# A change to a kernel

A Trainium2 kernel in raw Bass. Each change is traced through the code before it is run; then its result is given, and at the end why.

## The inputs

From the reference program:

~~~python
kernel_name = 'mk_hybrid_d1_jaxref_r8_18f616'
~~~

The reference program's inputs, by name, type and shape:

~~~text
L0_attn_a_x: float32 [16, 256, 128]
L0_attn_a_c_attn_w: float32 [384, 128]
L0_attn_a_c_attn_b: float32 [384]
L0_attn_a_q2l_w: float32 [32, 8]
L0_attn_a_q2l_b: float32 [32]
L0_attn_a_kv2l_w: float32 [32, 8]
L0_attn_a_kv2l_b: float32 [32]
L0_attn_a_l2o_w: float32 [8, 32]
L0_attn_a_l2o_b: float32 [8]
L0_attn_a_wqk_w: float32 [32, 32]
L0_attn_a_wqk_b: float32 [32]
L0_attn_a_cproj_w: float32 [128, 128]
L0_attn_a_cproj_b: float32 [128]
L0_attn_b_Wq: float32 [128, 128]
L0_attn_b_bq: float32 [128]
L0_attn_b_Wk: float32 [128, 128]
L0_attn_b_bk: float32 [128]
L0_attn_b_Wv: float32 [128, 128]
L0_attn_b_bv: float32 [128]
L0_attn_b_Wo: float32 [128, 128]
L0_attn_b_bo: float32 [128]
L0_ffn_gate_w: float32 [128, 8]
L0_ffn_gate_b: float32 [8]
L0_ffn_w1: float32 [8, 128, 512]
L0_ffn_b1: float32 [8, 512]
L0_ffn_w2: float32 [8, 512, 128]
L0_ffn_b2: float32 [8, 128]
~~~

## The kernel

This version passes the check below. Parts that the changes do not touch are left out, as marked.

~~~python
from contextlib import ExitStack
import itertools
import numpy as np
import concourse.bass as bass
from concourse import mybir
F32 = mybir.dt.float32
F32R = mybir.dt.float32r
BF16 = mybir.dt.bfloat16
F16 = mybir.dt.float16
I32 = mybir.dt.int32
ALU = mybir.AluOpType
ACT = mybir.ActivationFunctionType
AX = mybir.AxisListType.X
P = 128
B, S, D = 16, 256, 128
T = B * S
NT = T // P
H, HD, L = 16, 8, 32
G = 4
CH = 512
NCH = T // CH
CT = CH // P
UNITS = 8
E, F = 8, 512
FT = F // P
ROWS = 256
RB = ROWS // P
TILES = 2 * T // ROWS + E - 1
BLOCKS = TILES * RB
NH = NT // 2
EARLY = -(-(2 * NH * P - E * (ROWS - 1)) // ROWS)
FIRST_DONE = 2 * NH * P // ROWS + E - 1
# ... lines 33 to 39 stand in the diff
_at = 0
for _name, _n in (("ident", P), ("cos", S), ("sin", S), ("block_no", BLOCKS), ("token_no", NH), ("prefer", E),
# ... lines 42 to 76 left out
class Order:
    def __init__(self, eng, sem):
        self.eng, self.sem, self.base, self.n = eng, sem, 0, 0
    def did(self, ins):
        self.n += 1
        return ins.then_inc(self.sem, 1)
    def settle(self):
        self.eng.wait_ge(self.sem, self.n + self.base)
    def then(self, ins):
        self.did(ins)
        self.settle()
# ... lines 88 to 97 left out
def number(steps):
    last, freed, kinds, same = {}, {True: 0, False: 0}, {}, {}
# ... lines 100 to 102 left out
        s.freed = freed[s.by_act]
        s.before = last.get(s.bank)
# ... lines 105 to 110 left out
def extras(units, bank, by_act):
    return [Step({units[0]: "rank", units[1]: "table"}[unit], 0, 0, bank, by_act) if unit in units else None for unit in range(NCH * UNITS)]
class PlanA:
    ROUTE = 44
# ... lines 115 to 118 left out
    def __init__(self):
        self.prologue = [Step(k, g, 0, bank) for k, g, bank in self.FIRST]
        self.project, self.second, self.close = [], [], []
        for unit in range(NCH * UNITS):
            c, u = divmod(unit, UNITS)
            ahead, g = divmod(unit // 2 + 2, G)
            self.project.append(Step("key" if u % 2 else "query", g, ahead, 7) if ahead < NCH else None)
            near, g = divmod(unit // 2 + 1, G)
            self.second.append(Step("query2", g, near, 7) if u % 2 == 0 and near < NCH else None)
# ... lines 128 to 134 stand in the diff
    def find(self, kind, g, c):
        return self.at[kind, g, c]
def statistics_a(unit):
    c, u = divmod(unit, UNITS)
# ... lines 139 to 152 left out
class Plan:
    FIRST = [("prep", 0, 7), ("query", 0, 6), ("key", 0, 5), ("query", 1, 7), ("key", 1, 6), ("value", 0, 4)]
    EARLY = [("query", 0), ("key", 0), ("query", 1), ("key", 1), ("query", 2), ("key", 2), ("query", 3), ("key", 3)]
    LATE = [("turn", 0, -1), ("turn", 1, -1), ("value", 0, 1), ("gate_t", 0, -2), ("out_t", 0, -1), ("out", 0, -1), ("gate", 0, -2), ("prep", 0, 2)]
    FIRST_EARLY = [("query", 2, 0), ("query", 3, 0), None, ("query", 0, 1), ("query", 1, 1), ("query", 2, 1), ("query", 3, 1), ("value", 0, 1)]
# ... lines 158 to 164 stand in the diff
        for unit in range(NCH * UNITS):
            c, u = divmod(unit, UNITS)
            early, late = ((*self.EARLY[u], 1), self.LATE[u]) if c else (self.FIRST_EARLY[u], self.FIRST_LATE[u])
            if unit == NCH * UNITS - 1:
                late = ("turn", 0, 0)
# ... lines 170 to 176 stand in the diff
    def find(self, kind, g, c):
        return self.at[kind, g, c]
def norm_b(c):
    return c + 1 if c < 3 else 2 * c - 2
# ... lines 181 to 185 left out
        return (2, range(2 * u, 2 * u + 2)) if u < 4 else (3, range(2 * u - 8, 2 * u - 6))
    return (c + 3, range(u, u + 1)) if c + 3 < NCH else None
# ... lines 188 to 200 stand in the diff
        return c - 2, gate_norm_b(c - 2), (range(0, 1), range(1, 2), range(2, 4))[u], 1
    return None
# ... lines 203 to 209 stand in the diff
CLOSING = ("turn", "out_t", "out", "gate_t", "gate")
def results_at(i):
    k = 2 * (i - RESULTS_AT)
    return (k // (2 * CT), range(k % (2 * CT), k % (2 * CT) + 2)) if 0 <= k < RESULTS else None
def program(nc, x, c_attn_w, c_attn_b, q2l_w, q2l_b, kv2l_w, kv2l_b, l2o_w, l2o_b, wqk_w, wqk_b, cproj_w, cproj_b,
# ... lines 215 to 220 left out
    with ExitStack() as ctx:
        def sb(name, shape, dt=F32, scope=ctx):
            return scope.enter_context(nc.sbuf_tensor(name, shape, dt))
        def sem(name):
            return ctx.enter_context(nc.semaphore(name))
        X = sb("X", [P, NT, D])
        C = sb("C", [P, KEPT_W])
        ident = C[:, _COLS["ident"][0]:_COLS["ident"][1]]
        def con(name, rows=P):
            at, end = _COLS[name]
            return C[0:rows, at:end] if end <= KEPT_W else C_prep[0:rows, at - KEPT_W:end - KEPT_W]
        ident_b = sb("ident_b", [P, P], BF16)
        causal_b = sb("causal_b", [P, P], BF16)
        before_b = sb("before_b", [P, P], BF16)
        ones_b = sb("ones_b", [P, P], BF16)
        W1 = sb("W1", [P, E * F])
        W2 = sb("W2", [P, E * FT * D])
        gate = sb("gate", [P, E])
# ... lines 239 to 252 left out
        for name in "ab":
            layers[name] = dict(
                hi=[sb(f"{name}_proj{m}_hi", [P, H * L], F32R) for m in range(2)],
                lo=[sb(f"{name}_proj{m}_lo", [P, H * L], F32R) for m in range(2)],
# ... lines 257 to 260 left out
        wqk_blk = sb("wqk_blk", [P, P])
# ... lines 262 to 269 stand in the diff
        count = sb("count", [P, 2, E])
        count_i = sb("count_i", [P, 2, E], I32)
        tiles_of, tiles_to, tiles_from = (sb(name, [P, 3, E]) for name in ("tiles_of", "tiles_to", "tiles_from"))
        zeros = sb("zeros", [P, 3 * E])
# ... lines 274 to 281 stand in the diff
        emap_f = sb("emap_f", [1, TILES, 3 * E])
        emap_s = sb("emap_s", [1, 4, TILES])
        expert_of = sb("expert_of", [1, TILES], I32)
# ... lines 285 to 313 left out
        first_hot, second_hot = sb("first_hot", [P, NT, E]), sb("second_hot", [P, NT, E])
# ... lines 315 to 322 stand in the diff
            x_lo = sb("x_lo", [P, 2, CH], F32R, att)
# ... lines 324 to 346 left out
        with ExitStack() as moe:
# ... lines 348 to 350 left out
            w1_hi = sb("w1_hi", [P, 2, F], F32R, moe)
# ... lines 352 to 359 left out
        first_loaded = sem("first_loaded")
# ... lines 361 to 367 left out
        experts_loaded = sem("experts_loaded")
# ... lines 369 to 372 left out
        dve_own = sem("dve_own")
        att_sems = {n: {k: sem(f"{n}_{k}") for k in (
            "w_ready", "freed_act", "freed_dve", "hi_ready", "queries_ready", "keys_ready", "s_ready", "max_ready", "mt_ready",
            "st_ready", "exp_done", "masked", "pv_ready", "o_copied", "ln_ready", "var_ready", "rstd_ready", "root_ready", "biased")} for n in "ab"}
        att_sems["a"].update({k: sem(f"a_{k}") for k in (
            "mt_copied", "queries_swapped", "keys_swapped", "straight_ready", "queries_roped", "keys_roped", "key_hi_ready", "query_hi_ready")})
# ... lines 379 to 385 stand in the diff
        attended = {n: sem(f"attended_{n}") for n in "ab"}
        stored = sem("stored")
        block = ctx.enter_context(nc.Block())
        N_FIRST, N_WEIGHTS, N_REST = 9, 3, 12
        @block.sync
        def _(sp):
# ... lines 392 to 395 left out
            with nc.allow_non_contiguous_dma(reason="small transposed weights"):
                for dst, src in small:
                    sp.dma_start(dst, src).then_inc(first_loaded, 16)
                sp.dma_start(l2o_row[:, :], l2o_b.rearrange("(a o) -> a o", a=1)).then_inc(weights_loaded, 16)
                sp.dma_start(b3[:, :], c_attn_b.rearrange("(s p) -> p s", p=P)).then_inc(weights_loaded, 16)
            for dst, src in ((cp[:, :], cproj_w), (layers["a"]["out_b"][:, :], cproj_b.partition_broadcast(P)),
                             (layers["b"]["out_b"][:, :], bo.partition_broadcast(P)), (layers["b"]["v_bias"][:, :], bv.partition_broadcast(P))):
                sp.dma_start(dst, src).then_inc(rest_loaded, 16)
            sp.dma_start(X[:, CT:2 * CT, :], x_tiles[:, CT:2 * CT, :]).then_inc(x1_loaded, 16)
            sp.dma_start(X[:, 2 * CT:NT, :], x_tiles[:, 2 * CT:NT, :]).then_inc(x2_loaded, 16)
# ... lines 406 to 409 left out
            for n, e_ in (("a", "1"), ("b", "2")):
                m, me = att_sems[n], moe_sems[e_]
# ... lines 412 to 427 left out
        def _(pool):
            nc.gpsimd.memset(neg_half[:, :], -0.5).then_inc(constant_ready, 1)
            pool.wait_ge(constant_ready, 1)
            def root(m, nth, which=0):
                pool.wait_ge(m["var_ready"], nth)
                nc.gpsimd.tensor_tensor(rstd[:, which, :], var_eps[:, which, :], neg_half[:, :], ALU.pow).then_inc(m["root_ready"], 1)
                pool.wait_ge(m["root_ready"], nth)
                nc.gpsimd.tensor_tensor(shift[:, which, :], neg_mean[:, which, :], rstd[:, which, :], ALU.mult).then_inc(m["rstd_ready"], 1)
# ... lines 436 to 444 left out
            def attention_a():
                m, w, plan = att_sems["a"], layers["a"], PlanA()
                two = lambda ap: ap.rearrange("p (b s) -> p b s", b=2)
                turned = [0]
# ... lines 449 to 454 left out
                def end_rope(s):
# ... lines 456 to 458 left out
                    dst = k_w[:, :] if which else q_rope[:, s.g % 2, :]
# ... lines 460 to 518 left out
            def experts(n):
                m = moe_sems[n]
                att = "a" if n == "1" else "b"
                pool.wait_ge(m["slots_ready"], 1)
                pool.wait_ge(kept[att][0], 16 * 4)
                for i in range(TILES):
                    if i == EARLY:
                        pool.wait_ge(m["slots_ready"], 2)
                        pool.wait_ge(kept[att][1], 16 * 4)
                    if i >= 4:
                        pool.wait_ge(m["turned"], i - 3)
                    for b_ in range(RB):
                        k = i * RB + b_
                        nc.gpsimd.indirect_dma_start(
                            out=xg[:, i % 4, b_, :], out_offset=None, in_=normed if i >= EARLY else normed[0:NH * P, :],
                            in_offset=bass.IndirectOffsetOnAxis(ap=source[:, k:k + 1], axis=0)).then_inc(m[f"row{i % 4}"], 16)
                    if results_at(i):
                        if i == RESULTS_AT:
                            for r in range(4):
                                pool.wait_ge(m[f"stored{r}"], 16 * len(range(r, FIRST_DONE, 4)))
# ... lines 539 to 544 stand in the diff
            pool.wait_ge(const_loaded, 16)
            pool.wait_ge(rest_loaded, 16 * N_REST)
            pairs = lambda ap, p2: ap.rearrange("p (a s j d) -> p a s j d", a=2, j=G, s=2)[:, p2, :, :, :]
            turned_pairs = lambda ap, p2: ap.rearrange("p (a j s d) -> p a s j d", a=2, j=G, s=2)[:, p2, :, :, :]
# ... lines 549 to 554 stand in the diff
            experts("2")
            for c in range(RESULTS // (2 * CT), NCH):
                gather_results("2", c)
        @block.vector
        def _(dve):
            own = Order(dve, dve_own)
            v = nc.vector
            def tile_statistics(c, tiles, which=0):
                for t in tiles:
                    own.did(v.bn_stats(stats[:, which, t, :], X[:, c * CT + t, :]))
            def end_statistics(m, which=0):
                own.settle()
                for t in range(CT):
                    own.did(v.bn_aggr(mv[:, which, t, :], stats[:, which, t, :]))
                own.settle()
                v.tensor_scalar(neg_mean[:, which, :].unsqueeze(2), mv[:, which, :, 0:1], -1.0, None, ALU.mult)
                v.tensor_scalar(var_eps[:, which, :].unsqueeze(2), mv[:, which, :, 1:2], EPS, None, ALU.add).then_inc(m["var_ready"], 1)
            def statistics(m, c, which=0):
                tile_statistics(c, range(CT), which)
                end_statistics(m, which)
# ... lines 575 to 645 left out
            def halves_b():
                for k in range(2):
                    halves(lb["hi"][k][:, :], lb["lo"][k][:, :], pad[k][:, :, :].rearrange("p h l -> p (h l)"))
                own.then(v.tensor_tensor(bqk_all[:, :, :, :].rearrange("p m g j -> p (m g) j"), bqk_turned[:, :].rearrange("p (m j) -> p m j", j=G),
                                         con("group_mask").unsqueeze(1).broadcast_to([P, 2 * G, G]), ALU.mult))
                own.then(v.tensor_reduce(lb["bias"][:, :, :], bqk_all[:, :, :, :], AX, ALU.add))
                own.did(v.tensor_scalar(lb["bias"][:, 0, :], lb["bias"][:, 0, :], float(HD) ** -0.5, None, ALU.mult))
# ... lines 653 to 659 stand in the diff
                at = bank[s.bank]
                if s.kind == "prep":
                    dve.wait_ge(m["hi_ready"], s.c + 1)
                    v.tensor_tensor(x_lo[:, s.c % 2, :], at, x_hi[:, s.c % 2, :].bitcast(F32), ALU.subtract).then_inc(m["freed_dve"], 1)
                elif s.kind == "value":
                    dve.wait_ge(m["w_ready"], s.made)
                    heads = lambda ap: ap.rearrange("p (p2 s2 j d) -> p p2 s2 j d", p2=2, s2=2, j=G)
                    for p2 in range(2):
                        for s2 in range(2):
                            ins = v.tensor_tensor(
# ... lines 670 to 672 left out
                    ins.then_inc(m["freed_dve"], 1)
                elif s.kind == "query":
                    dve.wait_ge(m["queries_minus"], s.stacked)
                    v.scalar_tensor_tensor(qs[:, s.c % 2, s.g, :, :].rearrange("p b s -> p (b s)"), at, w["bias"][:, 0, s.g:s.g + 1],
                                           minus[:, 0, :].bitcast(F32), ALU.add, ALU.add).then_inc(m["freed_dve"], 1)
# ... lines 678 to 693 left out
                    v.tensor_tensor(xs, at, xs, ALU.add).then_inc(m["freed_dve"], 1)
# ... lines 695 to 721 left out
            def choose(part, lo, hi, me):
# ... lines 723 to 733 left out
                if part == 3:
                    own.then(v.tensor_tensor(chosen_b[:, at, :], first_hot[:, at, :], second_hot[:, at, :], ALU.add))
                    own.then(v.tensor_tensor(gap[:, at], top[1][:, at], top[0][:, at], ALU.subtract))
                    if hi % NH == 0:
                        v.memset(mark[:, 0:1], 0.0).then_inc(me["mask_ready"], 1)
                        v.memset(mark[:, 1:2], 0.0).then_inc(me["gap_ready"], 1)
            def weigh(h, me):
                at = slice(h * NH, (h + 1) * NH)
                dve.wait_ge(me["exp_ready"], h + 1)
                own.then(v.tensor_scalar(exp_sum[:, at], gap_exp[:, at], 1.0, None, ALU.add))
# ... lines 744 to 760 stand in the diff
                own.then(v.tensor_tensor(tiles_from[:, 0:n, :], tiles_to[:, 0:n, :], tiles_of[:, 0:n, :], ALU.subtract))
# ... lines 762 to 784 left out
            def lanes(h):
                at = slice(h * NH, (h + 1) * NH)
                own.then(v.tensor_copy(slot_of[:, :].rearrange("p (k t) -> p k t", k=2)[:, :, at], slot_f[:, :, at]))
                own.then(v.tensor_scalar(block_i[:, :, at], slot_of[:, :].rearrange("p (k t) -> p k t", k=2)[:, :, at], P.bit_length() - 1, None,
# ... lines 789 to 804 stand in the diff
                v.tensor_copy(source[:, 0:blocks], table2[:, 0, 0:blocks]).then_inc(me["slots_ready"], 1)
            def sources(me, at):
                own.did(v.tensor_scalar(table2[:, 0, :], at, 0.0, float(NH * P), ALU.is_gt, ALU.mult))
                own.then(v.tensor_copy(table2[:, 1, :], at))
                v.memset(mark[:, 2:3], 0.0).then_inc(me["table_copied"], 1)
# ... lines 810 to 812 left out
                v.tensor_copy(source[:, EARLY * RB:], table2[:, 1, EARLY * RB:]).then_inc(me["slots_ready"], 1)
            def early_experts():
                own.then(v.tensor_tensor(emap_f[:, 0:EARLY, 0:E], con("block_no", 1)[:, 0:EARLY].unsqueeze(2).broadcast_to([1, EARLY, E]),
                                         tiles_to[0:1, full, :].unsqueeze(1).broadcast_to([1, EARLY, E]), ALU.is_ge))
                own.then(v.tensor_reduce(emap_s[:, 0, 0:EARLY], emap_f[:, 0:EARLY, 0:E], AX, ALU.add))
                own.then(v.tensor_scalar(emap_s[:, 1, 0:EARLY], emap_s[:, 0, 0:EARLY], float(E - 1), None, ALU.min))
                own.then(v.tensor_copy(expert_of[:, 0:EARLY], emap_s[:, 1, 0:EARLY]))
            def late_experts():
                n, at = TILES - EARLY, slice(EARLY, TILES)
                every = tiles_to[0:1, :, :].rearrange("p s e -> p (s e)")
                own.then(v.tensor_tensor(emap_f[:, at, :], con("block_no", 1)[:, at].unsqueeze(2).broadcast_to([1, n, 3 * E]),
                                         every.unsqueeze(1).broadcast_to([1, n, 3 * E]), ALU.is_ge))
                own.then(v.tensor_reduce(emap_s[:, 0, at], emap_f[:, at, :], AX, ALU.add))
                for k in (1, 2):
                    own.did(v.tensor_scalar(emap_s[:, k, at], emap_s[:, 0, at], float(k * E), -float(E), ALU.is_ge, ALU.mult))
                own.settle()
                for k in (1, 2):
                    own.then(v.tensor_tensor(emap_s[:, 0, at], emap_s[:, 0, at], emap_s[:, k, at], ALU.add))
                own.then(v.tensor_scalar(emap_s[:, 3, at], emap_s[:, 0, at], float(E - 1), None, ALU.min))
                own.then(v.tensor_copy(expert_of[:, at], emap_s[:, 3, at]))
            def route_first(m, w, me, plan, unit):
                d = unit - plan.ROUTE
# ... lines 835 to 856 stand in the diff
                gates = 0
                for s in plan.epilogue:
                    closing(m, w, s, n == "a")
                    if s.kind == "out":
                        dve.wait_ge(m["freed_dve"], s.freed)
                        statistics(m, NCH - 1, 1 if n == "b" else 0)
                    if s.kind == "gate":
                        dve.wait_ge(m["freed_dve"], s.freed)
# ... lines 865 to 869 left out
            def attention_a():
                m, w, plan = att_sems["a"], layers["a"], PlanA()
                def swap(s):
                    which = 0 if s.kind == "query" else 1
                    dve.wait_ge(m["freed_act"], s.freed)
# ... lines 875 to 919 left out
            def attention_b():
# ... lines 921 to 931 left out
                for unit in range(NCH * UNITS):
# ... lines 933 to 944 left out
                        closing(m, w, plan.late[unit], False)
# ... lines 946 to 955 stand in the diff
                            tile_statistics(3, range(3))
                    else:
                        if u == 3 and c + 2 < NCH:
                            end_statistics(m)
                        if adds_at(unit) and rows[0] % 2:
                            dve.wait_ge(moe_sems["1"]["got_used"], chunk * 2 * CT + rows[0] + 1)
                            tile_statistics(chunk, range(rows[0] // 2, rows[0] // 2 + 1))
                        if u == 6:
                            dve.wait_ge(m["freed_dve"], plan.find("out", 0, c - 1).freed)
# ... lines 965 to 969 left out
            def experts(n):
# ... lines 971 to 973 left out
                def split_rows(i):
                    r = i % 4
                    dve.wait_ge(m["turned_hi"], i + 1)
# ... lines 977 to 987 stand in the diff
                    if i >= 4:
                        dve.wait_ge(m[f"stored{r}"], 16 * (i // 4))
                    dve.wait_ge(m["down_ready"], i + 1)
                    v.tensor_tensor(y_rows[:, r, :, :], y_bank[r % 2][:, 0:ROWS].rearrange("p (b d) -> p b d", b=RB),
                                    b2_rows[:, bass.ds(e, 1), :].broadcast_to([P, RB, D]), ALU.add).then_inc(m["y_ready"], 1)
                def route_second(i):
                    if i == 0:
                        dve.wait_ge(m["rank_ready"], 1)
                        own.then(v.tensor_copy(rank[:, :, :].rearrange("p t e -> p (t e)"), y_bank[1][:, 0:(NH + 1) * E]))
                        v.memset(mark[:, 3:4], 0.0).then_inc(m["rank_copied"], 1)
                        own.then(v.tensor_tensor(rank[:, :, :], rank[:, :, :], each_tile(count[:, 0, :], NH + 1), ALU.add))
# ... lines 999 to 1004 stand in the diff
                        slots(1)
# ... lines 1006 to 1016 stand in the diff
                split_rows(0)
                split_rows(1)
                dve.wait_ge(m["bias_ready"], 16)
                for i in range(TILES):
# ... lines 1021 to 1029 left out
                    if results_at(i - 1):
                        add_expert_rows(n, *results_at(i - 1), False)
# ... lines 1032 to 1037 stand in the diff
                    t, which = c * CT + k // 2, k % 2
                    dve.wait_ge(m[f"got{k}"], c * 16 + 16)
                    if which:
                        dve.wait_ge(m["got_used"], c * (2 * CT) + k)
                    xs = X[:, bass.ds(t, 1), :].rearrange("p a d -> p (a d)")
                    ins = v.scalar_tensor_tensor(xs, got[:, k, :], weight[which][:, bass.ds(t, 1)], xs, ALU.mult, ALU.add)
                    ins.then_inc(m["got_used"], 1)
                if settle:
                    dve.wait_ge(m["got_used"], c * (2 * CT) + (rows[-1] + 1))
# ... lines 1047 to 1054 left out
        def _(act):
            s = nc.scalar
            def normal(n, c, nth, sent, tiles=range(CT), which=0):
                m = att_sems[n]
                act.wait_ge(m["rstd_ready"], nth)
                if sent > 0:
                    act.wait_ge(kept[n][(sent - 1) // 4], 16 * ((sent - 1) % 4 + 1))
                for t in tiles:
                    ins = s.activation(xn[:, t, :], X[:, c * CT + t, :], ACT.Identity, bias=shift[:, which, t:t + 1], scale=rstd[:, which, t:t + 1])
                if tiles[-1] == CT - 1:
                    ins.then_inc(m["ln_ready"], 1)
# ... lines 1066 to 1136 left out
            def attention_b():
                m, w, plan = att_sems["b"], layers["b"], Plan()
                def step(st):
                    at = bank[st.bank]
                    if st.kind in ("query", "key"):
# ... lines 1142 to 1145 left out
                        elif st.same:
                            act.wait_ge(m["freed_dve"], st.same.freed)
                        if which:
                            s.activation(whole[:, which, :], at, ACT.Identity, bias=w["bias"][:, which, st.g:st.g + 1])
                        s.activation(minus[:, which, :], at, ACT.Identity, bias=minus_bias[:, which, st.g:st.g + 1],
                                     scale=con("stack")[:, which:which + 1]).then_inc(m["freed_act" if which else "queries_minus"], 1)
                    elif st.kind in ("prep", "out_t", "gate_t"):
# ... lines 1153 to 1158 stand in the diff
                        step(plan.early[unit])
                    exponent(m, unit, 0)
# ... lines 1161 to 1175 left out
            def experts(n):
                m = moe_sems[n]
                gap_exponent(n, 1)
                def turned_high(i):
                    r = i % 4
                    act.wait_ge(m["turned"], i + 1)
                    if i >= 2:
                        act.wait_ge(m["up_ready"], i - 1)
                    s.activation(xg_hi[:, r % 2, :], r_bank[r % 2][:, 0:ROWS], ACT.Copy).then_inc(m["turned_hi"], 1)
                def gelu(i):
                    r = i % 4
                    if i == EARLY:
                        act.wait_ge(m["slots_ready"], 2)
                    e = act.value_load(expert_of[0:1, bass.ds(i, 1)], min_val=0, max_val=E - 1)
                    act.wait_ge(m["up_ready"], i + 1)
                    if i >= 2:
                        act.wait_ge(m["down_ready"], i - 1)
                    for k in range(FT):
                        ins = s.activation(hid[:, r % 2, k, :], h_bank[r % 2][k // 2][:, k % 2 * ROWS:(k % 2 + 1) * ROWS], ACT.Gelu,
# ... lines 1195 to 1201 stand in the diff
                for i in range(TILES):
                    if i + 2 < TILES:
# ... lines 1204 to 1209 stand in the diff
            act.dma_start(C_prep[:, :], const[:, KEPT_W:CONST_W]).then_inc(first_loaded, 16)
# ... lines 1211 to 1216 left out
            with nc.allow_non_contiguous_dma(reason="biases as columns"):
                for dst, src in rest:
                    act.dma_start(dst, src).then_inc(rest_loaded, 16)
# ... lines 1220 to 1224 left out
        def _(pe):
            t_ = nc.tensor
            pe.wait_ge(dve_prep, 1)
            t_.matmul(bank[0][0:HD, 0:HD], kv2l_n[:, :], l2o_t[:, :], start=True, stop=True).then_inc(pe_prep, 1)
# ... lines 1229 to 1248 left out
            def turn_weights_b():
# ... lines 1250 to 1254 left out
                t_.matmul(bank[3][:, D:D + 2 * H], con("stack8", HD), bqk[:, :, :].rearrange("p m h -> p (m h)"), start=True, stop=True).then_inc(pe_prep, 1)
# ... lines 1256 to 1259 left out
            def bank_free(m, s):
                if s.before and s.before.by_act:
                    pe.wait_ge(m["freed_act"], s.before.freed)
                elif s.before:
                    pe.wait_ge(m["freed_dve"], s.before.freed)
            def ranks(h, at):
                t_.matmul(at[:, 0:NH * E], before_b[:, :], chosen_b[:, h * NH:(h + 1) * NH, :].rearrange("p t e -> p (t e)"), start=True, stop=False,
                          skip_group_check=True)
                for t in range(NH):
                    ins = t_.matmul(at[:, (t + 1) * E:(NH + 1) * E], ones_b[:, :], chosen_b[:, h * NH + t:h * NH + t + 1, :].broadcast_to([P, NH - t, E]),
# ... lines 1270 to 1278 stand in the diff
                if s.kind in ("prep", "gate_t"):
# ... lines 1280 to 1282 left out
                elif s.kind == "value":
                    pe.wait_ge(m["freed_dve"], plan.find("prep", 0, s.c).freed)
# ... lines 1285 to 1287 left out
                elif s.kind in ("query", "key"):
                    pe.wait_ge(m["freed_dve"], plan.find("prep", 0, s.c).freed)
# ... lines 1290 to 1315 left out
            def causal(banks):
                for j in banks:
                    diagonal = bank[j].rearrange("p (a k) -> p a k", k=P)[:, 0:3:2, :]
                    t_.matmul(diagonal, ident_b[:, :], causal_b[:, :].unsqueeze(1).broadcast_to([P, 2, P]), start=True, stop=False,
                              skip_group_check=True)
# ... lines 1321 to 1325 left out
            def weighted(m, unit, g, b_, at):
# ... lines 1327 to 1329 left out
                for kb in range(2):
                    for j in range(G):
                        ins = t_.matmul(bank[6][j * L:(j + 1) * L, at + kb * P:at + S], v_aug[:, unit // UNITS % 2, 2 * b_ + kb, g * G + j, :],
                                        PT[:, unit % 2, j // 2, 1 - kb:3 - 2 * kb, j % 2, :], start=(unit % G == 0 and kb == 0), stop=(g % 2 == 1 and kb == 1),
                                        skip_group_check=True)
                ins.then_inc(m["pv_ready"], 1)
            def attention_a():
# ... lines 1337 to 1344 left out
                def phase(unit, pair, next_unit):
                    turned, straight = [(2 * pair + h, 4 + h) for h in range(2)], [(2 - 2 * pair + h, 2 - 2 * pair + h) for h in range(2)]
# ... lines 1347 to 1419 left out
            def attention_b():
# ... lines 1421 to 1424 left out
                def scores(unit):
# ... lines 1426 to 1432 left out
                    for j in range(G):
                        rows = slice(j * L, (j + 1) * L)
                        ins = t_.matmul(bank[j][:, P:3 * P], qs[rows, c % 2, g, b_, P:S], ks[rows, c % 2, g, b_, :], start=False, stop=True,
                                        skip_group_check=True)
                    ins.then_inc(m["s_ready"], 1)
                def turned_scores(unit, pair):
# ... lines 1439 to 1443 left out
                    for k in range(2):
                        rows = slice((2 * pair + k) * L, (2 * pair + k + 1) * L)
                        t_.matmul(bank[4 + k][:, P:3 * P], ks[rows, c % 2, g, b_, 0:P], q_aug[rows, :, :].rearrange("p b q -> p (b q)"), start=True, stop=False,
                                  skip_group_check=True)
                    for k in range(2):
                        rows = slice((2 * pair + k) * L, (2 * pair + k + 1) * L)
                        ins = t_.matmul(bank[4 + k][:, 0:P], ks[rows, c % 2, g, b_, P:S], q_aug[rows, 1, :], start=False, stop=True,
                                        skip_group_check=True)
# ... lines 1452 to 1485 left out
            def experts(n):
                m = moe_sems[n]
                def turn_rows(i):
                    r = i % 4
                    pe.wait_ge(m[f"row{r}"], 16 * (i // 4 + 1) * RB)
                    if i >= 2:
                        pe.wait_ge(m["split"], i - 1)
                    for b_ in range(RB):
                        ins = t_.transpose(r_bank[r % 2][:, b_ * P:(b_ + 1) * P], xg[:, r, b_, :], ident)
                    ins.then_inc(m["turned"], 1)
# ... lines 1496 to 1502 stand in the diff
                        cols = slice(k * P, (k + 1) * P)
                        ins = product(h_bank[r % 2][k // 2][:, k % 2 * ROWS:(k % 2 + 1) * ROWS], w1_hi[:, r % 2, cols], w1_lo[:, r % 2, cols],
                                      xg_hi[:, r % 2, :], xg_lo[:, r % 2, :])
                    ins.then_inc(m["up_ready"], 1)
                def down(i):
                    r = i % 4
                    if i == EARLY:
                        pe.wait_ge(m["slots_ready"], 2)
                    e = pe.value_load(expert_of[0:1, bass.ds(i, 1)], min_val=0, max_val=E - 1)
                    pe.wait_ge(m["gelu_ready"], i + 1)
# ... lines 1513 to 1570 left out
~~~

## The check

Each version is built for the chip and then run in the instruction-level simulator with its race detector on. The run must end, and the outputs must be finite and agree with the reference within bounds. A version can fail by a data race, a semaphore race, a deadlock, NaN or inf, wrong values, a read of memory that it has not written, or a refusal by the build. The simulator fills memory that was never written with NaN and refuses most reads of bytes that still belong to an earlier tile. The race detector takes semaphore waits and drains, with what follows from them, as order. Queue order serves between TensorE's matmuls and transposes, except in the row-tile case below; on another engine it does not order a compute instruction's write after an earlier compute instruction's read, whatever the distance. It also counts as data races, when nothing orders them, two engines on one PSUM bank and 32-partition quadrant, reads included; two matmuls from different row tiles of one tiling mode into one bank and quadrant; and two Pool instructions in which different Q7 cores both read or both write the same 16 partitions, the cores being counted from each operand's start partition. A wait on an engine's compute instruction covers its earlier compute instructions. Most reads of SBUF or PSUM bytes last written under another tensor's name are refused, padding included.

## Change 1, to the kernel above

~~~diff
--- before.py
+++ after.py
@@ -33,7 +33,8 @@
 FIRST_BLOCKS = FIRST_DONE * RB
 RESULTS_AT = FIRST_DONE + 5
 RESULTS = 4 * CT
-TABLE_AT = EARLY - 2
+HIGH_BY_ACT = EARLY + 1
+TABLE_AT = EARLY - 3
 EPS = 1e-5
 MASKED = -1e30
 _COLS = {}
@@ -128,7 +129,7 @@
             close = (self.CLOSE if c else self.FIRST_CLOSE)[u]
             self.close.append(Step(close[0], close[1], c + close[2], 7) if close and 0 <= c + close[2] < NCH else None)
         self.epilogue = [Step(k, g, NCH - 1 + dc, bank) for k, g, dc, bank in self.LAST]
-        self.extra = extras((self.ROUTE + 5, self.ROUTE + 15), 7, ("query",))
+        self.extra = extras((self.ROUTE + 4, self.ROUTE + 16), 7, ("query",))
         in_cycles = itertools.chain(*zip(self.second, self.project, self.close, self.extra))
         self.steps = [*self.prologue, *(s for s in in_cycles if s), *self.epilogue]
         self.at = number(self.steps)
@@ -158,7 +159,7 @@
     FIRST_LATE = [("key", 2, 0), ("key", 3, 0), ("prep", 0, 1), ("key", 0, 1), ("key", 1, 1), ("key", 2, 1), ("key", 3, 1), ("prep", 0, 2)]
     LAST = [("turn", 1, 0, 7), ("gate_t", 0, -1, 0), ("out_t", 0, 0, 1), ("gate", 0, -1, 2), ("out", 0, 0, 3), ("gate_t", 0, 0, 7), ("gate", 0, 0, 0)]
     BY_ACT = ("key", "out_t", "gate_t")
-    ROUTE = 47
+    ROUTE = 46
     def __init__(self):
         self.prologue = [Step(k, g, 0, bank, self.BY_ACT) for k, g, bank in self.FIRST]
         self.early, self.late = [], []
@@ -170,7 +171,7 @@
             for places, s in ((self.early, early), (self.late, late)):
                 places.append(Step(s[0], s[1], c + s[2], 7, self.BY_ACT) if s and 0 <= c + s[2] < NCH else None)
         self.epilogue = [Step(k, g, NCH - 1 + dc, bank, self.BY_ACT) for k, g, dc, bank in self.LAST]
-        self.extra = extras((self.ROUTE + 5, self.ROUTE + 15), 7, self.BY_ACT)
+        self.extra = extras((self.ROUTE + 4, self.ROUTE + 16), 7, self.BY_ACT)
         in_cycles = itertools.chain(*zip(self.early, self.late, self.extra))
         self.steps = [*self.prologue, *(s for s in in_cycles if s), *self.epilogue]
         self.at = number(self.steps)
@@ -188,13 +189,13 @@
 def adds_at(unit):
     c, u = divmod(unit, UNITS)
     if c == 0:
-        return {2: (2, range(0, 4)), 4: (2, range(4, 8)), 6: (3, range(0, 4)), 7: (3, range(4, 6))}.get(u)
+        return (2, range(2 * u - 2, 2 * u)) if 1 <= u < 5 else (3, range(2 * u - 10, 2 * u - 8)) if u else None
     chunk, k = (c + 3, u - 2) if u >= 2 else (c + 2, u + 6)
     return (chunk, range(k, k + 1)) if chunk < NCH else None
 def normal_at(unit):
     c, u = divmod(unit, UNITS)
     if c == 0:
-        return {1: (1, norm_b(1), range(CT), 0), 5: (2, norm_b(2), range(CT), 0)}.get(u)
+        return (2, norm_b(2), range(CT), 0) if u == 5 else None
     if u in (5, 6) and c + 2 < NCH:
         return c + 2, norm_b(c + 2), range(2 * u - 10, 2 * u - 8), 0
     if u < 3 and c > 1:
@@ -203,7 +204,7 @@
 def root_at(unit):
     c, u = divmod(unit, UNITS)
     if c == 0:
-        return {1: (norm_b(1), 0), 4: (norm_b(2), 0)}.get(u)
+        return (norm_b(2), 0) if u == 4 else None
     if u == 3 and c + 2 < NCH:
         return norm_b(c + 2), 0
     return (gate_norm_b(c - 1), 1) if u == 7 else None
@@ -262,8 +263,9 @@
         wqk_bias = sb("wqk_bias", [P, 1])
         b1_cols = sb("b1_cols", [P, E * FT])
         slot_of = sb("slot_of", [P, 2 * NT], I32)
-        lane_no = sb("lane_no", [P, P], F16)
-        block_no = sb("block_no", [P, BLOCKS], F16)
+        lane_no = sb("lane_no", [P, P, NH], F16)
+        block_no = sb("block_no", [P, BLOCKS, NH], F16)
+        token_no = sb("token_no", [P, NH], F16)
         top = [sb(f"top{k}", [P, NT]) for k in range(3)]
         gap, gap_exp, exp_sum = (sb(name, [P, NT]) for name in ("gap", "gap_exp", "exp_sum"))
         rank = sb("rank", [P, NH + 1, E])
@@ -274,8 +276,8 @@
         jump = sb("jump", [P, 8, E])
         slot_f = sb("slot_f", [P, 2, NT])
         block_i = sb("block_i", [P, 2, NT], I32)
-        block_f = sb("block_f", [P, 2, NT])
-        lane_f = sb("lane_f", [P, 2, NT])
+        block_f = sb("block_f", [P, 2, NT], F16)
+        lane_f = sb("lane_f", [P, 2, NT], F16)
         table1 = sb("table1", [P, FIRST_BLOCKS])
         table2 = sb("table2", [P, 2, BLOCKS])
         source = sb("source", [P, BLOCKS], I32)
@@ -315,8 +317,8 @@
         chosen_b = sb("chosen_b", [P, NT, E], BF16)
         rest, work = sb("rest", [P, NH, E]), sb("work", [P, NH, E])
         logit = sb("logit", [P, NT, E])
-        lane_hot = sb("lane_hot", [P, 2 * NH, P], F16)
-        block_hot = sb("block_hot", [P, 2 * NH, BLOCKS], F16)
+        lane_hot = sb("lane_hot", [P, 2, P, NH], F16)
+        block_hot = sb("block_hot", [P, 2, BLOCKS, NH], F16)
         got = sb("got", [P, 2 * CT, D])
         with ExitStack() as att:
             x_hi = sb("x_hi", [P, 2, CH], F32R, att)
@@ -379,7 +381,7 @@
         att_sems["b"].update({k: sem(f"b_{k}") for k in ("aug_ready", "queries_minus")})
         moe_sems = {n: {k: sem(f"m{n}_{k}") for k in (
             "gap_ready", "exp_ready", "mask_ready", "rank_ready", "rank_copied", "hots_ready", "table_ready", "table_copied", "slots_ready",
-            "row0", "row1", "row2", "row3", "turned", "turned_hi", "split", "staged", "up_ready", "gelu_ready",
+            "row0", "row1", "row2", "row3", "turned", "turned_hi", "split", "high", "staged", "up_ready", "gelu_ready",
             "down_ready", "bias_ready", "y_ready", "stored0", "stored1", "stored2", "stored3",
             *(f"got{k}" for k in range(2 * CT)), "got_used")} for n in "12"}
         kept = {n: [sem(f"kept{h}_{n}") for h in range(2)] for n in "ab"}
@@ -539,6 +541,7 @@
                         gather_results(n, *results_at(i))
                 if n == "1":
                     root(att_sems["b"], 1)
+                    root(att_sems["b"], 2, 1)
                 for r in range(4):
                     pool.wait_ge(m[f"stored{r}"], 16 * len(range(r, TILES, 4)))
             root(att_sems["a"], 1)
@@ -549,6 +552,10 @@
             for p2 in range(2):
                 nc.gpsimd.tensor_copy(turned_pairs(wo_turned[:, :], p2), pairs(wb[:, 3, :], p2)).then_inc(wo_ready, 1)
                 nc.gpsimd.tensor_copy(turned_pairs(cp_turned[:, :], p2), pairs(cp[:, :], p2)).then_inc(wo_ready, 1)
+            pool.wait_ge(first_loaded, 16 * N_FIRST)
+            nc.gpsimd.tensor_copy(lane_no[:, :, :], con("lane_no").unsqueeze(2).broadcast_to([P, P, NH]))
+            nc.gpsimd.tensor_copy(block_no[:, :, :], con("block_no").unsqueeze(2).broadcast_to([P, BLOCKS, NH]))
+            nc.gpsimd.tensor_copy(token_no[:, :], con("token_no"))
             attention_a()
             experts("1")
             attention_b()
@@ -653,7 +660,7 @@
                 own.then(v.tensor_scalar(lb["bias"][:, 1, :], lb["bias"][:, 1, :], con("one24"), None, ALU.add))
                 for k in range(2):
                     own.did(v.tensor_scalar(minus_bias[:, k, :], lb["bias"][:, k, :], con("stack")[:, k:k + 1], None, ALU.mult))
-                for dst, src in ((before_b, "before"), (lane_no, "lane_no"), (block_no, "block_no")):
+                for dst, src in ((before_b, "before"),):
                     own.did(v.tensor_copy(dst[:, :], con(src)))
                 own.settle()
             def closing(m, w, s, pairs_first):
@@ -744,17 +751,20 @@
                 own.then(v.reciprocal(weight[0][:, at], exp_sum[:, at]))
                 own.did(v.tensor_tensor(weight[1][:, at], weight[0][:, at], gap_exp[:, at], ALU.mult))
             full, part_, more = 0, 1, 2
-            def lay_out(h):
-                own.then(v.tensor_scalar(count[:, 1, :], count[:, 0, :] if h == 0 else count[:, 0, :], 0.0 if h == 0 else float(ROWS - 1), None, ALU.add))
+            def tile_counts(h):
+                own.then(v.tensor_scalar(count[:, 1, :], count[:, 0, :], 0.0 if h == 0 else float(ROWS - 1), None, ALU.add))
                 own.then(v.tensor_copy(count_i[:, 0, :], count[:, 1, :]))
                 own.then(v.tensor_scalar(count_i[:, 1, :], count_i[:, 0, :], ROWS.bit_length() - 1, None, ALU.logical_shift_right))
                 if h == 0:
                     own.then(v.tensor_copy(tiles_of[:, full, :], count_i[:, 1, :]))
+                else:
+                    own.then(v.tensor_copy(jump[:, 4, :], count_i[:, 1, :]))
+            def lay_out(h):
+                if h:
+                    own.then(v.tensor_tensor(tiles_of[:, more, :], jump[:, 4, :], jump[:, 7, :], ALU.subtract))
+                else:
                     own.then(v.scalar_tensor_tensor(jump[:, 0, :], tiles_of[:, full, :], -float(ROWS), count[:, 0, :], ALU.mult, ALU.add))
                     own.then(v.tensor_scalar(tiles_of[:, part_, :], jump[:, 0, :], 0.0, None, ALU.is_gt))
-                else:
-                    own.then(v.tensor_copy(jump[:, 4, :], count_i[:, 1, :]))
-                    own.then(v.tensor_tensor(tiles_of[:, more, :], jump[:, 4, :], jump[:, 7, :], ALU.subtract))
                 n = 2 + h
                 flat = lambda ap: ap[:, 0:n, :].rearrange("p s e -> p (s e)")
                 own.then(v.tensor_tensor_scan(flat(tiles_to), flat(tiles_of), zeros[:, 0:n * E], 0.0, ALU.add, ALU.add))
@@ -789,16 +799,21 @@
                                          ALU.logical_shift_right))
                 own.then(v.tensor_copy(block_f[:, :, at], block_i[:, :, at]))
                 own.then(v.scalar_tensor_tensor(lane_f[:, :, at], block_f[:, :, at], -float(P), slot_f[:, :, at], ALU.mult, ALU.add))
-            def hots(h, lo, hi, me):
-                blocks = BLOCKS if h else FIRST_BLOCKS
-                for at in range(lo, hi):
-                    t, k = divmod(at, 2)
-                    where = slice(h * NH + t, h * NH + t + 1)
-                    v.tensor_scalar(lane_hot[:, at, :], lane_no[:, :], lane_f[:, k, where], None, ALU.is_equal)
-                    ins = v.tensor_scalar(block_hot[:, at, 0:blocks], block_no[:, 0:blocks], block_f[:, k, where], con("token_no")[:, t:t + 1],
-                                          ALU.is_equal, ALU.mult)
-                if hi == 2 * NH:
+            def hots(h, k, me):
+                blocks, at = BLOCKS if h else FIRST_BLOCKS, slice(h * NH, (h + 1) * NH)
+                own.did(v.tensor_tensor(block_hot[:, k, 0:blocks, :], block_no[:, 0:blocks, :],
+                                        block_f[:, k, at].unsqueeze(1).broadcast_to([P, blocks, NH]), ALU.is_equal))
+                own.settle()
+                ins = v.tensor_tensor(block_hot[:, k, 0:blocks, :], block_hot[:, k, 0:blocks, :],
+                                      token_no[:, :].unsqueeze(1).broadcast_to([P, blocks, NH]), ALU.mult)
+                if k:
                     ins.then_inc(me["hots_ready"], 1)
+            def lane_hots(h, k):
+                at = slice(h * NH, (h + 1) * NH)
+                for half in range(2):
+                    lanes_ = slice(half * P // 2, (half + 1) * P // 2)
+                    v.tensor_tensor(lane_hot[:, k, lanes_, :], lane_no[:, lanes_, :], lane_f[:, k, at].unsqueeze(1).broadcast_to([P, P // 2, NH]),
+                                    ALU.is_equal)
             def first_sources(me):
                 blocks = EARLY * RB
                 own.then(v.tensor_scalar(table2[:, 0, 0:blocks], table1[:, 0:blocks], -1.0, 0.0, ALU.add, ALU.max))
@@ -835,22 +850,27 @@
                 if 0 <= d < 4:
                     choose(d, 0, NH, me)
                 elif d == 5:
-                    weigh(0, me)
+                    own.then(v.tensor_copy(count[:, 0, :], rank[:, NH, :]))
+                    tile_counts(0)
                 elif d == 6:
-                    own.then(v.tensor_copy(count[:, 0, :], rank[:, NH, :]))
                     lay_out(0)
                 elif d == 7:
                     offsets(0)
-                    early_experts()
                 elif d == 8:
                     slots(0)
                 elif d == 9:
                     slots_of(0)
                 elif d == 10:
                     lanes(0)
-                if 10 < d < 15:
-                    hots(0, 8 * (d - 11), 8 * (d - 10), me)
-                if d == 16:
+                elif d in (11, 12):
+                    lane_hots(0, d - 11)
+                elif d in (13, 14):
+                    hots(0, d - 13, me)
+                elif d == 15:
+                    early_experts()
+                elif d == 16:
+                    weigh(0, me)
+                elif d == 17:
                     first_sources(me)
             def close(m, w, plan, n):
                 me = moe_sems["1" if n == "a" else "2"]
@@ -946,10 +966,6 @@
                     if c == 0:
                         if adds_at(unit):
                             add_expert_rows("1", *adds_at(unit))
-                        if u == 0:
-                            tile_statistics(1, range(CT))
-                        if u == 1:
-                            end_statistics(m)
                         if u == 4:
                             statistics(m, 2)
                         if u == 7:
@@ -977,11 +993,11 @@
                     v.tensor_tensor(xg_lo[:, r % 2, :], r_bank[r % 2][:, 0:ROWS], xg_hi[:, r % 2, :].bitcast(F32), ALU.subtract).then_inc(m["split"], 1)
                 def stage(i):
                     r, e = i % 4, expert(i)
-                    if i >= 2:
+                    w = W1[:, bass.ds(e * F, F)]
+                    if i >= HIGH_BY_ACT:
                         dve.wait_ge(m["up_ready"], i - 1)
-                    w = W1[:, bass.ds(e * F, F)]
-                    v.tensor_copy(w1_hi[:, r % 2, :], w).then_inc(m["staged"], 1)
-                    dve.wait_ge(m["staged"], i * 2 + 1)
+                        v.tensor_copy(w1_hi[:, r % 2, :], w).then_inc(m["high"], 1)
+                    dve.wait_ge(m["high"], i + 1)
                     v.tensor_tensor(w1_lo[:, r % 2, :], w, w1_hi[:, r % 2, :].bitcast(F32), ALU.subtract).then_inc(m["staged"], 1)
                 def finish(i):
                     r, e = i % 4, expert(i)
@@ -999,6 +1015,7 @@
                         own.then(v.tensor_copy(count[:, 0, :], rank[:, NH, :]))
                         weigh(1, m)
                     elif i == 1:
+                        tile_counts(1)
                         lay_out(1)
                         offsets(1)
                     elif i == 2:
@@ -1006,11 +1023,13 @@
                         slots_of(1)
                     elif i == 3:
                         lanes(1)
-                        hots(1, 0, 4, m)
-                    elif i < TABLE_AT:
-                        hots(1, 4 + 10 * (i - 4), min(14 + 10 * (i - 4), 2 * NH), m)
-                        if i + 1 == TABLE_AT:
-                            late_experts()
+                        lane_hots(1, 0)
+                    elif i == 4:
+                        lane_hots(1, 1)
+                        hots(1, 0, m)
+                    elif i == 5:
+                        hots(1, 1, m)
+                        late_experts()
                 dve.wait_ge(experts_loaded, 32)
                 stage(0)
                 stage(1)
@@ -1032,6 +1051,9 @@
                     if n == "1" and i == RESULTS_AT + CT + 1:
                         dve.wait_ge(m["got_used"], 2 * CT)
                         statistics(att_sems["b"], 0)
+                    if n == "1" and i == TILES - 1:
+                        dve.wait_ge(m["got_used"], 4 * CT)
+                        statistics(att_sems["b"], 1, 1)
             def add_expert_rows(n, c, rows, settle=True):
                 m = moe_sems[n]
                 for k in rows:
@@ -1153,6 +1175,7 @@
                         turned_rows(m, st)
                 for st in plan.prologue:
                     step(st)
+                normal("b", 1, norm_b(1), 0, range(CT), 1)
                 for unit in range(NCH * UNITS):
                     c = unit // UNITS
                     if plan.early[unit]:
@@ -1195,7 +1218,15 @@
                                            bias=b1_cols[:, bass.ds(e * FT + k, 1)])
                     ins.then_inc(m["gelu_ready"], 1)
                 act.wait_ge(b1_loaded, 16)
+                def weights_high(i):
+                    r, e = i % 4, act.value_load(expert_of[0:1, bass.ds(i, 1)], min_val=0, max_val=E - 1)
+                    if i >= 2:
+                        act.wait_ge(m["up_ready"], i - 1)
+                    s.activation(w1_hi[:, r % 2, :], W1[:, bass.ds(e * F, F)], ACT.Copy).then_inc(m["high"], 1)
                 act.wait_ge(m["slots_ready"], 1)
+                act.wait_ge(experts_loaded, 32)
+                weights_high(0)
+                weights_high(1)
                 turned_high(0)
                 turned_high(1)
                 gelu(0)
@@ -1204,6 +1235,10 @@
                         turned_high(i + 2)
                     if i + 1 < TILES:
                         gelu(i + 1)
+                    if i + 2 < HIGH_BY_ACT:
+                        if i + 2 == EARLY:
+                            act.wait_ge(m["slots_ready"], 2)
+                        weights_high(i + 2)
                     if n == "1" and i == TILES - 3:
                         normal("b", 0, 1, 0)
             act.dma_start(X[:, 0:CT, :], x_tiles[:, 0:CT, :]).then_inc(x0_loaded, 16)
@@ -1270,9 +1305,10 @@
                                     start=False, stop=(t == NH - 1), skip_group_check=True)
                 return ins
             def tokens_of(h, at):
-                for k in range(2 * NH):
-                    ins = t_.matmul(at, lane_hot[:, k, :], block_hot[:, k, 0:BLOCKS if h else FIRST_BLOCKS], start=(k == 0), stop=(k == 2 * NH - 1),
-                                    skip_group_check=True)
+                for k in range(2):
+                    for t in range(NH):
+                        ins = t_.matmul(at, lane_hot[:, k, :, t], block_hot[:, k, 0:BLOCKS if h else FIRST_BLOCKS, t], start=(k + t == 0),
+                                        stop=(k == 1 and t == NH - 1), skip_group_check=True)
                 return ins
             def common(m, w, plan, s, nth, batches, moe):
                 at = bank[s.bank]
@@ -1496,7 +1532,7 @@
                 def up(i):
                     r = i % 4
                     pe.wait_ge(m["split"], i + 1)
-                    pe.wait_ge(m["staged"], i * 2 + 2)
+                    pe.wait_ge(m["staged"], i + 1)
                     if i >= 2:
                         pe.wait_ge(m["gelu_ready"], i - 1)
                     for k in range(FT):
~~~

### Trace

1. Inventory of the diff.
- Constants: HIGH_BY_ACT = EARLY+1; TABLE_AT drops from EARLY-2 to EARLY-3.
- Both plans: rank extra at ROUTE+4, table extra at ROUTE+16; Plan.ROUTE 47→46. Bank 7.
- adds_at, normal_at, root_at: new schedule for chunk 0 of layer b.
- lane_no and block_no gain an NH dimension; token_no is new; block_f and lane_f become F16; lane_hot and block_hot are re-laid.
- Semaphore "high" added.
- Pool: root(b, 2, 1), three copies after a first_loaded wait.
- DVE: copies dropped from halves_b; lay_out split; hots and lane_hots vectorised; route_first reordered; statistics of chunk 1 moved to experts("1"); stage reads a high half made elsewhere; route_second reordered.
- ACT: normal("b", 1) after the prologue; weights_high.
- PE: tokens_of strides; up waits `staged` at i+1.

2. Numbers. NT=32, NH=16, TILES=32+7=39, BLOCKS=78. EARLY=ceil((4096-2040)/256)=9. FIRST_DONE=23, FIRST_BLOCKS=46, RESULTS_AT=28, HIGH_BY_ACT=10, TABLE_AT=6.

3. Does each tile get exactly one "high"? ACT issues weights_high(0), (1), then i+2 for i=0..7, so tiles 0..9. DVE makes tiles 10..38 under `if i >= HIGH_BY_ACT`. Can ACT and DVE increments mix? DVE's stage(9) waits `high` ≥ 10, after all ten ACT increments, before its own first. The waits are met by one history only.

4. Slot reuse, w1_hi[r%2]. For tile 2, ACT waits up_ready ≥ 1: up(0) finished, and up(0) had waited staged ≥ 1, hence DVE's read of w1_hi slot 0 was over. DVE writes w1_lo slot 0 for tile 2 after high ≥ 3, which follows that same up_ready wait, so the removed DVE wait is replaced by a chain. Tile 10: DVE waits up_ready ≥ 9, tile 8 consumed. Tile 38: up_ready ≥ 37, tile 36. PE's `staged` wait i+1 matches one increment per tile.

5. ACT value_load of expert_of. Tiles 0..8 come from early_experts (d=15), before slots_ready at d=17; ACT waits slots_ready ≥ 1. Tile 9: `if i + 2 == EARLY` waits slots_ready ≥ 2, after late_experts in route_second(5). Can that wait hang? At i=7, turned_high(9) already waits turned ≥ 10, and Pool gathers tile 9 only after slots_ready 2. The added wait asks nothing new. DVE at its sixth tile needs high 9 at most, which ACT gives at i=6.

6. First ACT write of w1_hi in recycled moe memory. slots_ready 1 is set at unit 61 or 63, before the epilogue ends; is PE still reading attention buffers? `gap_exponent(n, 1)` comes first on ACT; its body is left out, but its half-1 exponent needs gap from choose over the second half, signalled by `gap_ready` in close, after the last gates. W1 itself is covered by experts_loaded 32. The suspicion finds no support.

7. Chunk 1 statistics. Results run i=28..35, two rows each, so 16 rows; DVE adds the last pair at i=36. At i=38 it waits got_used ≥ 16 = 4*CT and runs statistics with which=1, var_ready 2. Pool's root(b, 2, 1) follows its gather loop, so DVE can reach i=38. norm_b(1)=2 matches `act.wait_ge(m["rstd_ready"], nth)`. The removed unit-0 and unit-1 blocks held only the same statistics and their own settles.

8. xn overwritten by normal("b", 1) after the prologue. ACT's prologue contains the prep 0 step, which reads the PSUM result of PE's transposes of xn; those are finished. rstd[:, 1] is next rewritten by the root at unit 15, whose var_ready comes after a DVE chain through ln_ready 2. `sent` = 0 skips only a wait on stores of xn; layer a's were already skipped by normal("b", 0).

9. adds_at for c=0: u=1..4 give chunk 2 rows 0-1, 2-3, 4-5, 6-7; u=5..7 give chunk 3 rows 0..5. Chunk 2 is complete at u=4 before `statistics(m, 2)`; three tiles of chunk 3 are complete at u=7 for `tile_statistics(3, range(3))`. c=1 continues at row 6. The counts agree.

10. Pool copies. const_loaded and first_loaded (9*16, all of them, so C_prep included) are waited. Shapes [P,128,16], [P,78,16], [P,16] agree; SBUF only, all starting at partition 0. They carry no increment, but Pool's later roped signals cover them, and DVE reaches unit 55 of attention a through PE work that waits on those. Any reuse of C_prep's bytes by moe buffers is likewise after those signals.

11. F16 exactness. Block ≤ 77, lane ≤ 127, token number ≤ 2048, all exact. `lane_f` is formed with fp32 arithmetic inside VectorE, per the Trainium skill's VectorE page, so 77*128 does not round. block_hot was F16 already.

12. Hots ordering. In hots, the is_equal is followed by own.settle before the in-place multiply. Only k=1 increments hots_ready, covering both lane_hots and k=0. tokens_of covers 2*16 products, start at k+t=0, stop at k=1, t=15; weights are [P,128] at step 16, moving is [P,46] or [P,78]. Half 1 rewrites lane_hot at i=3 after the half-0 table was taken. tile_counts(1) fills jump 4 before lay_out(1) reads it.

13. Route timing. Rank at d=4 follows choose(3) at d=3; count is read at d=5. hots_ready at d=14 precedes the table at d=16 and first_sources at d=17; unit 46+17=63 is the last, so it runs.

14. Is ROUTE=46 too early? LATE[6] is gate with -2, so chunk 3's logits are taken at unit 46 itself. closing is printed ahead of the u==6 block, and `end_statistics` settles on instructions issued after closing, covering the logit write. The call of route_first is left out; nothing printed places it earlier.

15. TABLE_AT turned from odd 7 to even 6. The table's bank in experts is in left-out lines; whether it follows parity cannot be told. hots_ready 2 at i=5 and the table at 6 fit.

16. Space: lane_no grows 3840 B, block_no 2340 B, token_no 32 B, block_f and lane_f shrink by 256 B together, about 6 KB net; the total cannot be formed.

17. Weighing. No printed line gives a fault. The riskiest new access is ACT's write of w1_hi, closed by `act.wait_ge(m["up_ready"], i - 1)` and, at the start, by the gap exponent. Residual risk lies in the unit-46 placement and the table's bank. The forecast is a pass.

Verdict before the run: it passes the check (chance of passing: 77 in 100).

### Result

The version failed with a data race.

~~~text
RaceCondition: Single-core race (core 0)
READ(logit) without proper synchronization with prior op WRITE(logit) which is DVE instruction #1441, but this READ is only synchronized with DVE instructions through #1438.
Prior Instruction I-6146 : DVE TensorTensor wait:S[b_w_ready]>=97 out=[dt.float32@logit_set+96:[[256, 128], [1, 32]]] in=[dt.float32@PS_set+3584:[[4096, 128], [1, 32]], dt.float32@gate_bias_set:[[8, 128], [0, 4], [1, 8]]] op=AluOpType.add  update:S[b_freed_dve]++1
Current Instruction I-6152 : DVE TensorReduce out=[dt.float32@top0_set:[[32, 128], [1, 16]]] in=[dt.float32@logit_set:[[256, 128], [8, 16], [1, 8]]] op=AluOpType.max axis=AxisListType.X  update:S[dve_own]++1
~~~

## Trying a fix

DVE instruction #1441 (I-6146) adds gate_bias into logit_set+96: 32 floats, tiles 12 to 15, chunk 3. I-6152 is the maximum of choose(0, 0, NH, me) over 16 tiles; its DVE order reaches only #1438. The change's `ROUTE = 46` did this. LATE[6] is ("gate", 0, -2), so unit 46, c=5, u=6, writes chunk 3 through closing and starts the routing at once. At 47 the routing began one unit later. The u == 6 wait names out of chunk 4, closed at unit 45. Step 14 relied on end_statistics, which likely comes after the read. The gate increments b_freed_dve, so a repair can wait for its own count. Plan's find gives it under ("gate", 0, c - 2); the wait fits after closing, likely ahead of the left-out routing call. close already waits for its gates.

~~~diff
--- before.py
+++ after.py
@@ -979,4 +979,6 @@
                         if u == 6:
                             dve.wait_ge(m["freed_dve"], plan.find("out", 0, c - 1).freed)
+                            if unit == plan.ROUTE:
+                                dve.wait_ge(m["freed_dve"], plan.find("gate", 0, c - 2).freed)
                             tile_statistics(c - 1, range(CT), 1)
                         if u == 7:
~~~

At unit 46 the wait names the gate of chunk 3, whose increment belongs to the write of logit already issued by closing, so it cannot hang and orders choose(0) behind that write. No memory and no increment is added. Layer a and its experts lie before the failure in DVE order. What may still be hidden is layer b after unit 46 and the second experts pass, which share most code with the first. A pass is likely. Chance of passing: 87 in 100.

The patched version passed the check.

The pass confirms that the wait on chunk 3's gate stands before the read, which the try could only call likely, the routing call being left out. It cures the fault on layer b; the patched version was not run on a chip. The change stays whole. The start of `choose` would be another place. Restoring `ROUTE = 47` alone would put d = 17, and `first_sources`, past the last unit.

## Why change 1 failed

The check takes order on DVE from semaphore waits and drains, not from queue position. The Trainium skill's VectorE page agrees that the DRAIN does not make a same-engine read after a write safe. It also measured that one intervening DVE op removes the staleness. The patch's wait stands directly ahead of `tile_statistics(c - 1, range(CT), 1)`, and its pass puts the read after that wait, so the four `bn_stats` of that call lie between the write and the read. By that measurement stale data is not expected here on a chip, but the measurement is no guarantee of order.

Before the change, a wait or settle issued between the gate step and the next unit's `choose` likely ordered the write; it is not printed.

The trace in hindsight. Step 14 asked the right question and closed it wrongly. The `end_statistics(m)` call printed for c > 0 is guarded by `if u == 3 and c + 2 < NCH:`, so it does not run at u = 6. The left-out lines may hold another settle, but the message shows that none covering the write came before the read.

The step then took "nothing printed places it earlier" as closure, although no printed wait covered the gate write ahead of `choose`. Evaluating the guards at u = 6, and asking which step the `out` wait names, would have left the suspicion open. Step 17 still listed the unit-46 placement as a residual risk, but ranked the `w1_hi` write as the riskiest access. The pass of the patched version supports steps 3 and 4 on the `high` and `staged` counts and step 9 on the result rows.

To carry over. When a consumer moves a unit earlier on an engine other than TensorE, find the last producer of its full input range and name the wait or drain that covers that producer, directly or through a later instruction of its engine, evaluating each guard at that exact unit.
